# A change to a kernel

A Trainium2 kernel in raw Bass. Each change is traced through the code before it is run; then its result is given, and at the end why.

## The inputs

The reference program's inputs, by name, type and shape:

~~~text
x: float32 [3125, 64]
src: int32 [53125]
dst: int32 [53125]
edge_attr_64: float32 [53125, 64]
edge_weight: float32 [53125]
node_vec1: float32 [3125, 1]
node_vec1_n2: float32 [3125, 1]
L1_gnn_qTrans: float32 [64, 64]
L1_gnn_kTrans: float32 [64, 64]
L1_gnn_vTrans: float32 [64, 64]
L2_gnn_W_self: float32 [64, 64]
L2_gnn_b_self: float32 [64]
L2_gnn_W_neigh: float32 [64, 64]
L2_gnn_b_neigh: float32 [64]
L3_gnn_ps_w: float32 [1, 64]
~~~

## The kernel

This version passes the check below. Parts that the changes do not touch are left out, as marked.

~~~python
import concourse.bass as bass
from concourse import mybir
from contextlib import ExitStack
F32, F16, BF16, I32 = mybir.dt.float32, mybir.dt.float16, mybir.dt.bfloat16, mybir.dt.int32
SIZE = {F32: 4, I32: 4, F16: 2, BF16: 2}
ALU, ACT, AX = mybir.AluOpType, mybir.ActivationFunctionType, mybir.AxisListType
N, E, D = 3125, 53125, 64
P = 125
T = N // P
J = E // P
HEADS, HD = 4, D // 4
M1 = D + HEADS
TB = 7
NBANK = -(-T // TB)
K0, ALPHA, EPS = 10, 0.1, 1e-5
CJ = 25
ROUND = 12582912.0
L = 128
C = T + 1
Q = T * C
QT = -(-Q // L)
GSCALE = 4096.0
HSCALE = 2048.0
PSCALE = 4096.0
CH = 4
NCH = -(-T // CH)
JT = J // T
JP = JT + 1
BT = 5
W2 = 2 * C
JH = 9
TA = 14
AG = [4] * 6 + [2]
KG = [14, 12]
SU = 5
OW = L
CP = C // 2
CH2 = CP * L
TOP_W, TOP_CJ, TOP_N, NTOP = 3, 4, 5, 6
HALF = (T + 1) // 2
SPLIT = [(0, 120), (120, P)]
def graph_net(nc, x, src, dst, edge_attr, edge_weight, cj, ci,
              wq, wk, wv, w_self, b_self, w_neigh, b_neigh, ps_w, out):
    ctx = ExitStack()
    with ctx:
        def sb(name, shape, dt=F32):
            return ctx.enter_context(nc.sbuf_tensor(name, shape, dt))
        def sem(name):
            return ctx.enter_context(nc.semaphore(name))
        g_table = nc.dram_tensor("g_table", [N, D], F32).ap()
        kv_table = nc.dram_tensor("kv_table", [N, 2 * D], F32).ap()
        slot_rows = nc.dram_tensor("slot_rows", [3, Q * L], BF16).ap()
        w_table = nc.dram_tensor("w_table", [L * Q, 2], F32).ap()
        ohd_table = nc.dram_tensor("ohd_table", [T, L, CP * OW * 2], BF16).ap()
        ohs_table = nc.dram_tensor("ohs_table", [T, L, CP * OW * 2], BF16).ap()
        oht_table = nc.dram_tensor("oht_table", [T, L, 2 * CH2], BF16).ap()
        edge_place = nc.dram_tensor("edge_place", [E, 3], F32).ap()
# ... lines 58 to 62 left out
        turn_row = h_room[:, 0:CH2].bitcast(BF16).rearrange("p (u x) -> p u x", u=2)
# ... lines 64 to 70 left out
        sls_h = sb("sls_h", [L, Q], F16)
# ... lines 72 to 103 left out
            def __init__(self, at=0):
                self.at = at
# ... lines 106 to 130 left out
        def adj_oh_words(g, e, n):
            at = (2 * g + e) * KG[0] * OW // 2
            return hl_room[:, at:at + n * OW // 2].bitcast(BF16)
# ... lines 134 to 138 left out
        ohs_half = [w.rearrange("p (a r b) -> p a r b", a=n // 2, b=2) for w, n in zip(ohs_words, KG)]
# ... lines 140 to 220 left out
        parts2 = cv([P, T, 2, D], F16)
        def pairs(lanes, n):
            return lanes.rearrange("p (a b) -> p a b", b=2).unsqueeze(2).to_broadcast([L, n // 2, OW, 2])
        def nodes(n):
            return rep2[:, :, :].unsqueeze(1).to_broadcast([L, n // 2, OW, 2])
        ps = ctx.enter_context(nc.psum_tensor("ps", [L, 8, 512], F32))
        acc = ps[:, 2:2 + NBANK, :]
        EA_BLOCKS = -(-CJ * D // L)
        EA_GROUPS = [(c, a, min(4, EA_BLOCKS - a)) for c in range(J // CJ) for a in range(0, EA_BLOCKS, 4)]
        EA_RUN, EA_FLAG, EA_STD, EA_SORT = 8, 40, 44, 48
        EA_BETWEEN = (48, 50, 52, 54, 57, 59, 62, 64)
        EARLY = EA_FLAG // 4
        ea_v = edge_attr.rearrange("(p j) f -> p (j f)", p=P)
        class Sems(dict):
            def __missing__(self, name):
                self[name] = sem(name)
                return self[name]
        S = Sems()
        block = ctx.enter_context(nc.Block())
        PASSES = ["deg"] + ["l0"] * K0 + ["l1", "l2", "l3"]
        WIDTH = {"deg": 1, "l0": D, "l1": M1, "l2": D, "l3": D}
        GROUPS = {"l1": [2] * (C // 2), "l2": [6, 6, 6, 8], "l3": [6, 6, 6, 8]}
        BY_VEC, BY_ACT = 3, 1
        RING = 6
        BANKS = [0, 1, 6, 7]
        TURN = [(t, min(4, T - t)) for t in range(0, T, 4)]
        WAYS = "vavavav"
        PLAN = []
# ... lines 249 to 254 left out
        def turn(g):
            return sum(p[1] == PLAN[g][1] for p in PLAN[:g + 1])
        def made_by(g):
            return sum(p[0][2:] == "_x" for p in PLAN[:g + 1])
        def fill(layer, emit_h, emit_x):
            for g, (name, owner, first, n) in enumerate(PLAN):
                if name[:2] != layer:
                    continue
                if g >= len(BANKS):
                    nc.tensor.wait_ge(S["taken_" + PLAN[g - len(BANKS)][1]], turn(g - len(BANKS)))
                if name == layer + "_x":
                    h = PLAN.index(next(p for p in PLAN if p[0] == layer + "_h" and p[2] <= first < p[2] + p[3]))
                    nc.tensor.wait_ge(S["taken_" + PLAN[h][1]], turn(h))
                for k in range(n):
                    last = (emit_x if name == layer + "_x" else emit_h)(first + k, k, BANKS[g % len(BANKS)])
                last.then_inc(S["bank_full"], 1)
        def take(eng, me, layer, copy_h, use_x):
            for g, (name, owner, first, n) in enumerate(PLAN):
                if name == layer + "_h" and owner == me:
                    eng.wait_ge(S["bank_full"], g + 1)
                    copy_h(first, n, BANKS[g % len(BANKS)]).then_inc(S["taken_" + me], 1)
                if name == layer + "_x" and use_x is not None:
                    eng.wait_ge(S["bank_full"], g + 1)
                    if me == "v":
                        use_x(first, n, BANKS[g % len(BANKS)], made_by(g)).then_inc(S["taken_v"], 1)
                    else:
                        use_x(first, n, BANKS[g % len(BANKS)]).then_inc(S["high_made"], 1)
        def path(eng):
            eng.wait_ge(S["flag_ready"], 1)
            return eng.value_load(flag[0:1, 0:1], min_val=0, max_val=1)
        def one_hots_kept(eng):
            for u in range(2):
                for half in range(2):
                    eng.wait_ge(S[f"ohd_out{u}{half}"], 16 * ((T + 1 - u) // 2))
        LAST = 4
        KEPT = [0, 1, 2, 4]
        def kept_part(k):
            return sum(k >= a for a in KEPT) - 1
        ROOMS = 2
        SPREAD = 2
        def bank_of(m, q):
            return m + 4 if m < SPREAD and q % 2 else m
        def arrived(p, name, q, t, of=4):
            had = len(range(q, T, of)) if p == "l3" else 0
            return S[f"{name}{q}"], 16 * had + (t * 4 + (16 - 4 * (t % 4 if type(t) is int else q)))
        def tile_steps(eng, body, start=LAST, by=2):
            last = LAST
            for s in range(start):
                body(s, s % by, [k for k in range(last + 1) if k <= s])
            while (T - start) % by:
                body(start, start % by, range(last + 1))
                start += 1
            with eng.Fori(0, (T - start) // by) as i:
                for u in range(by):
                    body(i * by + (start + u), (start + u) % by, range(last + 1))
            for s in range(T, T + last):
                body(s, s % by, [k for k in range(last + 1) if s - k < T])
        def quad_steps(eng, body, start):
            last = LAST
            for s in range(start):
                body(s, s % 4, [k for k in range(last + 1) if k <= s], (s - 4) // 2)
            with eng.Fori(0, (T - start) // 4) as i:
                for u in range(4):
                    body(i * 4 + (start + u), (start + u) % 4, range(last + 1), i * 2 + (start + u - 4) // 2)
            for s in range(T, T + last):
                body(s, s % 4, [k for k in range(last + 1) if s - k < T], (s - 4) // 2)
        @block.sync
        def _(sp):
# ... lines 323 to 325 left out
            sp.wait_ge(S["psw2_clear"], 1)
            with nc.allow_non_contiguous_dma("two columns of the edge projection"):
                for e in range(2):
                    sp.dma_start(psw2[e * D:(e + 1) * D, CJ - 1 + e:CJ + e], ps_w.rearrange("o f -> f o")).then_inc(S["psw2_in"], 16)
# ... lines 330 to 341 left out
            sp.dma_start(w_table.rearrange("(r q) c -> r (q c)", r=L), blank).then_inc(S["w_cleared"], 16)
            with nc.allow_non_contiguous_dma("node vectors of one column"):
                sp.dma_start(cjs[:, :], cj.rearrange("(t p) o -> p (t o)", p=P)).then_inc(S["par_in"], 16)
                sp.dma_start(cis[:, :], ci.rearrange("(t p) o -> p (t o)", p=P)).then_inc(S["par_in"], 16)
            way = path(sp)
            def load_rows():
                sp.sem_inc(S["l1_ohT"], ROOMS)
                sp.sem_inc(S["l1_first"], ROOMS)
                def row(room, tab, d):
                    return sp.dma_start(room, slot_rows[tab, bass.ds(d * (C * L), C * L)].partition_broadcast(L))
                def body(d, par, on):
                    if 0 in on:
                        for e, tab in enumerate((1, 2)):
                            sp.wait_ge(S["l1_first" if e == 0 else "l1_ohT"], d + 1)
                            row(rows_l1[e][:, par], tab, d).then_inc(S[f"l1_row{e}{par}"], 16)
                    if 4 in on:
                        sp.wait_ge(S["l1_scat"], d - 3)
                        sp.dma_start(ohd_words[:, par], ohs_table[bass.ds(d - 4, 1)].rearrange("t p x -> p (t x)")
                                     ).then_inc(S[f"l1_ohd{par}"], 16)
                tile_steps(sp, body)
                sp.wait_ge(S["l1_ohT"], T + ROOMS)
            def load_one_hots(p):
                ng = len(GROUPS[p])
                def turned(d, q):
                    sp.dma_start(oht[q], oht_table[bass.ds(d, 1)].rearrange("t p x -> p (t x)")).then_inc(S[f"oht_in{q}"], 16)
                def odd(d, q):
                    sp.dma_start(odd_words[q // 2], ohd_table[bass.ds(d, 1)].rearrange("t p x -> p (t x)")).then_inc(S[f"odd_in{q}"], 16)
                def kept(k):
                    sp.dma_start(kept_ohd[:, k], ohd_table[2 * k]).then_inc(S[f"kept{kept_part(k)}"], 16)
                def body(d, q, on):
                    if 0 in on and not (type(d) is int and d < 4):
                        sp.wait_ge(S[p + "_gath"], (d - 1) * ng)
                        turned(d, q)
                    if 3 in on and q % 2 == 0 and not (type(d) is int and d < 8):
                        sp.wait_ge(S[p + "_scat"], d - 4)
                        odd(d - 3, (q + 1) % 4)
# ... lines 378 to 389 left out
                odd(3, 3)
                tile_steps(sp, body, 9, 4)
            def store_out():
                sp.wait_ge(S["out_ready"], 1)
                for a, b in SPLIT:
                    sp.dma_start(out.rearrange("(t p) f -> p t f", p=P)[a:b], xs[a:b, :, :]).then_inc(S["out_in"], 16)
                sp.wait_ge(S["out_in"], 32)
            with sp.If(way < 1):
                for a, b in SPLIT:
                    sp.dma_start(edge_place.rearrange("(p j) c -> p (j c)", p=P)[a:b], place[a:b].rearrange("p j c -> p (j c)")
                                 ).then_inc(S["place_out"], 16)
                sp.wait_ge(S["place_out"], 32)
                for a, b in ((0, 80), (80, BT * JT)):
                    sp.dma_start(placed[a:b], edge_place.rearrange("(b r p) c -> r b (p c)", r=BT * JT, p=P)[a:b]).then_inc(S["place_back"], 16)
                sp.wait_ge(S["rowT_ready"], 6)
                for e in range(3):
                    full = Q // L
                    sp.dma_start(slot_rows[e, 0:full * L * L].rearrange("(c q r) -> q c r", q=L, r=L),
                                 rowT[:, e, 0:full, :]).then_inc(S["rows_out"], 16)
                    sp.dma_start(slot_rows[e, full * L * L:Q * L].rearrange("(q r) -> q r", r=L),
                                 rowT[0:Q - full * L, e, full, :]).then_inc(S["rows_out"], 16)
                def keep_one_hots(d, u, at):
                    for half in range(2):
                        a = sum(KG[:half]) * OW
                        sp.wait_ge(S["adj_oh"], at + (2 * half + 2))
                        sp.dma_start(ohd_table[bass.ds(d, 1), :, a:a + KG[half] * OW].rearrange("t p x -> p (t x)"), dst_words[u][half]
                                     ).then_inc(S[f"ohd_out{u}{half}"], 16)
                with sp.Fori(0, T // 2) as i:
                    for u in range(2):
                        keep_one_hots(i * 2 + u, u, i * 8 + u * 4)
                keep_one_hots(T - 1, 0, (T - 1) * 4)
                sp.wait_ge(S["rows_out"], 96)
                sp.wait_ge(S["base_ready"], 1)
                sp.wait_ge(S["hl_ready"], NCH)
                def turn_half(t, half):
                    sp.wait_ge(S[f"turn_out{half}"], t * 16 + 16)
                    sp.dma_start(turn_row[:, half], slot_rows[0, bass.ds(t * (C * L) + half * CH2, CH2)].partition_broadcast(L)).then_inc(S[f"turn_in{half}"], 16)
                def keep_half(t, half):
                    a = sum(KG[:half]) * OW
                    sp.wait_ge(S["ohs_made"], t * 2 + (half + 1))
                    sp.dma_start(ohs_table[bass.ds(t, 1), :, a:a + KG[half] * OW].rearrange("t p x -> p (t x)"), ohs_words[half]
                                 ).then_inc(S[f"ohs_out{half}"], 16)
                    sp.wait_ge(S["turn_made"], t * 2 + (half + 1))
                    sp.dma_start(oht_table[bass.ds(t, 1), :, half * CH2:(half + 1) * CH2].rearrange("t p x -> p (t x)"), turn_row[:, half]
                                 ).then_inc(S[f"turn_out{half}"], 16)
                turn_half(0, 0)
                with sp.Fori(0, T - 1) as t:
                    turn_half(t, 1)
                    keep_half(t, 0)
                    turn_half(t + 1, 0)
                    keep_half(t, 1)
                turn_half(T - 1, 1)
                keep_half(T - 1, 0)
                keep_half(T - 1, 1)
                for half in range(2):
                    sp.wait_ge(S[f"turn_out{half}"], 16 * (T + 1))
                for half in range(2):
                    sp.wait_ge(S[f"ohs_out{half}"], 16 * (T + 1))
                for a, b in SPLIT:
                    sp.dma_start(xs[a:b, :, :], x.rearrange("(t p) f -> p t f", p=P)[a:b]).then_inc(S["x_back"], 16)
                sp.wait_ge(S["rows_out"], 96)
                sp.wait_ge(S["l0_done"], 1)
                load_rows()
                one_hots_kept(sp)
                sp.wait_ge(S["l1_agg"], 1)
                load_one_hots("l2")
                sp.wait_ge(S["l2_scat"], T + 2)
                load_one_hots("l3")
                store_out()
            with sp.Else():
                sp.dma_start(g_src, src.rearrange("(p j) -> p j", p=P)).then_inc(S["g_in"], 16)
                sp.dma_start(g_dst, dst.rearrange("(p j) -> p j", p=P)).then_inc(S["g_in"], 16)
                sp.dma_start(g_w, edge_weight.rearrange("(p j) -> p j", p=P)).then_inc(S["g_in"], 16)
                for c in range(J // CJ):
                    if c >= 2:
                        sp.wait_ge(S["g_ea_used"], c - 1)
                    sp.dma_start(ea[:, c % 2], ea_v[:, c * CJ * D:(c + 1) * CJ * D]).then_inc(S[f"g_ea_in{c % 2}"], 16)
                for n in range(K0):
                    sp.wait_ge(S["table_ready"], n + 1)
                    sp.dma_start(g_table.rearrange("(t p) f -> p t f", p=P), h[:, :, :]).then_inc(S["table_in"], 16)
                sp.wait_ge(S["table_ready"], K0 + 1)
                sp.dma_start(kv_table.rearrange("(t p) f -> p t f", p=P), kvs[:, :, D:]).then_inc(S["table_in"], 16)
                sp.dma_start(g_table.rearrange("(t p) f -> p t f", p=P), kvs[:, :, 0:D]).then_inc(S["table_in"], 16)
                sp.wait_ge(S["table_ready"], K0 + 2)
                sp.dma_start(g_table.rearrange("(t p) f -> p t f", p=P), h[:, :, :]).then_inc(S["table_in"], 16)
                sp.wait_ge(S["table_ready"], K0 + 3)
                sp.dma_start(g_table.rearrange("(t p) f -> p t f", p=P), h[:, :, :]).then_inc(S["table_in"], 16)
                store_out()
        @block.gpsimd
        def _(pool):
# ... lines 480 to 504 left out
            def gathers(n, p):
                k = 2 if p == "l1" else 1
                pool.wait_ge(S["table_in"], 16 * (n if p == "l0" else n + 1))
                with pool.Fori(0, J) as j:
                    pool.wait_ge(S["idx_ready"], n * J + 1 + j)
                    pool.sem_inc(S["gather_turn"], 1)
                    if p == "l1":
                        pool.indirect_dma_start(rows, None, kv_table, bass.IndirectOffsetOnAxis(idx_s, 0)).then_inc(S[f"gathered{n // 2}"], 16)
                        pool.indirect_dma_start(rows_q, None, g_table, bass.IndirectOffsetOnAxis(idx_d, 0)).then_inc(S[f"gathered{n // 2}"], 16)
                    else:
                        pool.indirect_dma_start(rows[:, 0:D], None, g_table, bass.IndirectOffsetOnAxis(idx_s, 0)).then_inc(S[f"gathered{n // 2}"], 16)
            with pool.If(way < 1):
                pool.wait_ge(S["pa_ready"], 1)
                pool.wait_ge(S["w_cleared"], 16)
                pool.wait_ge(S["wpa_ready"], 1)
                assert EARLY * CJ % SU == 0
                for g in range(J // SU):
                    if g * SU == EARLY * CJ:
# ... lines 523 to 531 left out
                pool.dma_start(wsl, w_table.rearrange("(r q) c -> r q c", r=L)).then_inc(S["wsl_in"], 16)
            with pool.Else():
                pool.wait_ge(S["g_free"], 1)
                pool.iota(node_i, pattern=[[1, N]], base=0, channel_multiplier=0).then_inc(S["g_pool"], 1)
                pool.memset(zeros, 0.0).then_inc(S["g_pool"], 1)
                for n in range(K0):
                    gathers(n + 1, "l0")
                gathers(K0 + 1, "l1")
                gathers(K0 + 2, "l2")
                gathers(K0 + 3, "l3")
        @block.scalar
        def _(act):
            def squares(n):
                for k, (a, b) in enumerate(((0, HALF), (HALF, T))):
                    act.wait_ge(S["centred"], 2 * n + k + 1)
                    act.activation(base[:, a:b, :], h[:, a:b, :], ACT.Square).then_inc(S["squared"], 1)
            def std_of_var(n):
                act.wait_ge(S["var_ready"], n)
                act.activation(std[:, :], var[:, :], ACT.Sqrt).then_inc(S["std_ready"], 1)
            def edge_layer(p):
                groups = GROUPS[p]
                ng = len(groups)
                m1 = 2 * M1 if p == "l1" else 2 * D
                if p == "l1":
# ... lines 556 to 561 left out
                    def rows(a, b):
                        for m in range(a, b):
                            act.wait_ge(S["l1_gath"], (s - 1) * ng + (2 * ng + m + 1))
                            if m == 0:
                                act.wait_ge(S["l1_val"], s)
                            act.activation(G1[:, 1 - par, 2 * m:2 * m + 2, :],
                                           ps[:, m % RING, 0:2 * 3 * D].rearrange("p (c f) -> p c f", c=2),
                                           ACT.Copy).then_inc(S["l1_rows"], 1)
# ... lines 570 to 603 left out
            def load_features(c):
                for a, b in SPLIT:
                    act.dma_start(ea_in[a:b, c % 2], ea_v[a:b, c * CJ * D:(c + 1) * CJ * D]).then_inc(S[f"ea_in{c % 2}"], 16)
            def turned_logits(c):
                act.wait_ge(S["ea_dot"], 4 * (c + 1))
                act.activation(zT[:, c], ps[0:CJ + 1, 7, 0:P], ACT.Copy).then_inc(S["z_turned"], 1)
            def turned_features(a, b):
                for g in range(a, b):
                    c, first, n = EA_GROUPS[g]
                    act.wait_ge(S["ea_T"], g + 1)
                    if g >= 2:
                        act.wait_ge(S["ea_dot"], g - 1)
                    act.activation(eaT[:, g % 2, 0:n * P], ps[:, 5 + g % 2, 0:n * P], ACT.Copy).then_inc(S["ea_turned"], 1)
                    if first + n == EA_BLOCKS and c + 2 < J // CJ:
                        load_features(c + 2)
                    if first == 0 and c and c != EARLY:
                        turned_logits(c - 1)
# ... lines 621 to 628 left out
            def turned_h(layer, to, x):
                take(act, "a", layer, lambda t, n, b: act.activation(
                    to[0:D, t:t + n, :], ps[0:D, b, 0:n * P].rearrange("p (t n) -> p t n", t=n), ACT.Copy), x)
            def chunks(i):
                for u in range(2):
                    for c in range(NCH):
                        n = u * NCH + c
                        act.wait_ge(S["mains"], i * (2 * NCH) + (n + 1))
                        act.wait_ge(S["combined"], i * (2 * NCH) + (n + 1))
                        w = min(CH, T - CH * c) * P
                        act.activation(part[:, n % 2, 0, 0:w], ps[:, c, 0:w], ACT.Copy, scale=1 / PSCALE).then_inc(S["part_high"], 1)
            with act.If(way < 1):
# ... lines 641 to 656 left out
                with act.Fori(0, T) as d:
# ... lines 658 to 662 left out
                    act.activation(adj[:, T - 1, bass.ds(d * P, P)], ps[0:P, 6, 0:P], ACT.Copy)
                    act.activation(spill[:, bass.ds(d, 1), :].rearrange("p s d -> p (s d)"), ps[0:P, 6, P:2 * P], ACT.Copy).then_inc(S["adj_taken"], 1)
                std_of_var(2)
                act.wait_ge(S["g_ready"], 1)
# ... lines 667 to 709 left out
        def _(vec):
            steps = [0]
            def step(ins):
                steps[0] += 1
                ins.then_inc(S["vec_step"], 1)
                vec.wait_ge(S["vec_step"], steps[0])
            class Chain:
                def __init__(self, name):
                    self.name, self.n = name, 0
                def __call__(self, ins, at=None):
                    self.n += 1
                    ins.then_inc(S[self.name], 1)
                    vec.wait_ge(S[self.name], self.n if at is None else at + self.n)
            def per_node(v):
                return v[:, :].unsqueeze(2).to_broadcast([P, T, D])
            n_norms = [0]
            def std_from_act():
                n_norms[0] += 1
                vec.wait_ge(S["std_ready"], n_norms[0])
            def first_norm():
                step(vec.tensor_reduce(mean[:, :], xs[:, :, :], AX.X, ALU.add))
                step(vec.tensor_scalar(mean[:, :], mean[:, :], 1.0 / D, None, ALU.mult))
                step(vec.tensor_tensor(h[:, :, :], xs[:, :, :], per_node(mean), ALU.subtract))
                step(vec.tensor_tensor(base[:, :, :], h[:, :, :], h[:, :, :], ALU.mult))
                step(vec.tensor_reduce(var[:, :], base[:, :, :], AX.X, ALU.add))
                vec.tensor_scalar(var[:, :], var[:, :], 1.0 / D, EPS, ALU.mult, ALU.add).then_inc(S["var_ready"], 1)
                std_from_act()
                step(vec.reciprocal(rstd[:, :], std[:, :]))
                step(vec.scalar_tensor_tensor(h[:, :, :], h[:, :, :], 0.0, per_node(rstd), ALU.max, ALU.mult))
# ... lines 739 to 759 left out
            def gather_aggregate(p):
# ... lines 761 to 763 left out
                with vec.Fori(0, J) as j:
                    vec.wait_ge(S["scattered"], b + j + 1)
                    here, there, here_f = (g_src, g_dst, g_srcf) if p == "l1" else (g_dst, g_src, g_dstf)
                    vec.tensor_copy(idx_d, here[:, bass.ds(j, 1)])
                    vec.tensor_copy(idx_s, there[:, bass.ds(j, 1)]).then_inc(S["idx_ready"], 1)
                    vec.tensor_scalar(hit, node_f, here_f[:, bass.ds(j, 1)], None, ALU.is_equal).then_inc(S["hit_ready"], 1)
                    if p == "deg":
                        vec.memset(msg[:, 0:1], 1.0).then_inc(S["msg_ready"], 1)
                    else:
                        vec.wait_ge(S[f"gathered{n // 2}"], (16 * J if n % 2 and n > 1 else 0) + k + j * k)
                    if p == "l0":
                        vec.tensor_copy(msg[:, 0:D], rows[:, 0:D]).then_inc(S["msg_ready"], 1)
                    if p == "l2":
                        vec.tensor_scalar(msg[:, 0:D], rows[:, 0:D], g_w[:, bass.ds(j, 1)], None, ALU.mult).then_inc(S["msg_ready"], 1)
                    if p == "l3":
                        vec.tensor_scalar(msg[:, 0:D], rows[:, 0:D], g_pa[:, bass.ds(j, 1)], None, ALU.mult).then_inc(S["msg_ready"], 1)
                    if p == "l1":
                        vec.tensor_tensor(qk, rows[:, 0:D], rows_q, ALU.mult).then_inc(S["qk_step"], 1)
# ... lines 782 to 796 left out
            def turned_h(layer, to, x):
                take(vec, "v", layer, lambda t, n, b: vec.tensor_copy(
                    to[0:D, t:t + n, :], ps[0:D, b, 0:n * P].rearrange("p (t n) -> p t n", t=n)), x)
            def low_qkv(t, n, b, made):
                vec.wait_ge(S["high_made"], made)
                return vec.tensor_tensor(parts[:, t:t + n, 1, :], ps[0:P, b, 0:n * 3 * D].rearrange("p (t n) -> p t n", t=n),
                                         parts[:, t:t + n, 0, :], ALU.subtract)
            def self_and_low(t, n, b, made):
                both = ps[0:P, b, 0:n * 2 * D].rearrange("p (t n) -> p t n", t=n)
                vec.wait_ge(S["high_made"], made)
                vec.tensor_tensor(xs[:, t:t + n, :], xs[:, t:t + n, :], both[:, :, 0:D], ALU.add)
                return vec.tensor_tensor(parts2[:, t:t + n, 1, :], both[:, :, D:], parts2[:, t:t + n, 0, :], ALU.subtract)
            def copied_qkv(t, n, b, made):
                return vec.tensor_copy(kvs[:, t:t + n, :], ps[0:P, b, 0:n * 3 * D].rearrange("p (t n) -> p t n", t=n))
            def self_and_neighbours(t, n, b, made):
                both = ps[0:P, b, 0:n * 2 * D].rearrange("p (t n) -> p t n", t=n)
                vec.tensor_tensor(xs[:, t:t + n, :], xs[:, t:t + n, :], both[:, :, 0:D], ALU.add)
                return vec.tensor_copy(h[:, t:t + n, :], both[:, :, D:])
# ... lines 815 to 821 left out
                def ohT_of(s, par, e):
                    if e == 0:
                        vec.wait_ge(S["l1_gath"], s * ng + ng)
                    vec.wait_ge(S[f"l1_row{e}{par}"], s * 8 + (16 - 8 * par))
                    vec.tensor_scalar(ohT[:, par, e], rows_l1[e][0:P, par], lane[0:P, :], None, ALU.is_equal
                                      ).then_inc(S["l1_ohT" if e else "l1_first"], 1)
# ... lines 828 to 954 left out
            def degree_norm():
                vec.tensor_copy(var[:, :], deg[:, :]).then_inc(S["var_ready"], 1)
                std_from_act()
                vec.reciprocal(rdeg[:, :], deg[:, :])
                step(vec.reciprocal(norm[:, :], std[:, :]))
            def attention_sum():
                step(vec.tensor_tensor(h[:, :, :].rearrange("p t (a d) -> p t a d", a=HEADS),
                                       agg[:, 0:T, 0:D].rearrange("p t (a d) -> p t a d", a=HEADS),
                                       agg[:, 0:T, D:M1].unsqueeze(3).to_broadcast([P, T, HEADS, HD]), ALU.mult))
                step(vec.tensor_tensor(xs[:, :, :], xs[:, :, :], h[:, :, :], ALU.add))
            def add_sums():
                step(vec.tensor_tensor(h[:, :, :], agg[:, 0:T, 0:D], per_node(coef), ALU.mult))
                step(vec.tensor_tensor(xs[:, :, :], xs[:, :, :], h[:, :, :], ALU.add))
            before = steps[0], n_norms[0]
            with vec.If(way < 1):
# ... lines 970 to 1011 left out
                def column(c):
                    return ps[0:P, c, 0:J].rearrange("p (t k) -> p t k", k=JT)
# ... lines 1014 to 1018 left out
                def sort_tile(t, par):
                    def over(tab, n):
                        return tab[:, bass.ds(t, 1), :].rearrange("p t (a b) -> p (t a) b", b=2).unsqueeze(2).to_broadcast([P, JP // 2, n, 2])
                    def numbers(n):
                        return rep2[0:P, 0:n, :].unsqueeze(1).to_broadcast([P, JP // 2, n, 2])
                    vec.wait_ge(S["to_slot"], t + 1)
                    vec.tensor_tensor(hit_col, numbers(W2), over(col_c, W2), ALU.is_equal).then_inc(S["hit_col"], 1)
                    vec.wait_ge(S["sorted"], t + 1)
                    vec.tensor_tensor(to_lane[par], numbers(L), over(lane_c, L), ALU.is_equal).then_inc(S["to_lane"], 1)
                    vec.wait_ge(S["hit_col"], t + 1)
                    vec.tensor_tensor(to_col[par], hit_col, over(load_c, W2), ALU.mult).then_inc(S["to_slot"], 1)
                vec.sem_inc(S["to_slot"], 1)
                with vec.Fori(0, T // 2) as i:
                    for u in range(2):
                        sort_tile(i * 2 + u, u)
# ... lines 1034 to 1043 left out
                fast(vec.tensor_scalar(sl, sl, -1.0, None, ALU.add))
                fast(vec.tensor_scalar(bits, sl, -1.0, None, ALU.is_equal))
                fast(vec.tensor_tensor(dl, dl, bits, ALU.subtract))
                vec.tensor_copy(sl_h[:, :], sl)
                vec.tensor_copy(dl_h[:, :], dl)
                for tab, tab_s in ((sl, sl_s), (dl, dl_s)):
                    by_tile = tab[:, :].rearrange("p (d c) -> p c d", c=C)
                    vec.tensor_copy(tab_s[:, :, 0:T], by_tile[:, 0:T, :])
                    fast(vec.tensor_copy(tab_s[:, :, T], by_tile[:, T, :]))
                fast(vec.tensor_copy(sls_h[:, :].rearrange("p (s c) -> p s c", c=C), sl_s))
                vec.sem_inc(S["slots_ready"], 1)
                def one_hots(d, half, u, out=None):
                    c, n = sum(KG[:half]), KG[half]
                    vec.tensor_tensor(src_oh[half], nodes(n), pairs(sl_h[:, bass.ds(d * C + c, n)], n), ALU.is_equal).then_inc(S["adj_oh"], 1)
                    if out is not None:
                        vec.wait_ge(S[f"ohd_out{u}{half}"], out)
                    vec.tensor_tensor(dst_oh[u][half], nodes(n), pairs(dl_h[:, bass.ds(d * C + c, n)], n), ALU.is_equal).then_inc(S["adj_oh"], 1)
                vec.wait_ge(S["pa_ready"], 2)
                one_hots(0, 0, 0)
                one_hots(0, 1, 0)
                def next_tile(i, u, out):
                    vec.wait_ge(S["adj_used"], i + 1)
                    one_hots(i + 1, 0, 1 - u, out)
                    vec.wait_ge(S["adj_mm"], i * 7 + 14)
                    one_hots(i + 1, 1, 1 - u, out)
                next_tile(0, 0, None)
                next_tile(1, 1, 16)
                with vec.Fori(0, (T - 3) // 2) as i:
                    for u in range(2):
                        next_tile(i * 2 + (u + 2), u, i * 16 + (16 + 16 * u))
# ... lines 1074 to 1079 left out
                fast(vec.tensor_scalar(coef[:, :], norm[:, :], GSCALE, None, ALU.mult))
                fast(vec.tensor_tensor(h[:, :, :], h[:, :, :], per_node(coef), ALU.mult))
                vec.sem_inc(S["g_ready"], 1)
                one_hots_kept(vec)
                fast(vec.tensor_copy(hl[0:P, 0, :, 0:D], h[:, :, :]))
                fast(vec.tensor_tensor(hl[0:P, 0, :, D:], h[:, :, :], hl[0:P, 0, :, 0:D], ALU.subtract))
                fast(vec.tensor_scalar(coef[:, :], rdeg[:, :], (1 - ALPHA) * PSCALE, None, ALU.mult))
                vec.wait_ge(S["rows_out"], 96)
                fast(vec.memset(part[:, :, :, CH * P:], 0.0))
                vec.sem_inc(S["mains_taken"], NCH)
                vec.sem_inc(S["hl_ready"], NCH)
                vec.sem_inc(S["sums_read"], 1)
                vec.wait_ge(S["base_ready"], 1)
                def low_sums(i, n):
                    c = n % NCH
                    w = min(CH, T - CH * c) * P
                    vec.wait_ge(S["part_high"], i * (2 * NCH) + (n + 1))
                    vec.scalar_tensor_tensor(part[:, n % 2, 1, 0:w], ps[:, c, 0:w], 1 / PSCALE, part[:, n % 2, 0, 0:w],
                                             ALU.mult, ALU.subtract).then_inc(S["mains_taken"], 1)
                def new_nodes(i, n, last):
                    u, c = n // NCH, n % NCH
                    k = min(CH, T - CH * c)
                    t = slice(CH * c, CH * c + k)
                    turned = ps[0:P, 7, 0:k * D].rearrange("p (t f) -> p t f", t=k)
                    to = h[:, t, :] if last else h_new[:, 0:k, :]
                    if last and c == 0:
                        for half in range(2):
                            vec.wait_ge(S[f"turn_out{half}"], 16 * (T + 1))
                    vec.wait_ge(S["combined"], i * (2 * NCH) + (n + 3))
                    vec.wait_ge(S["hl_ready"], i * (2 * NCH) + (n + NCH))
                    vec.tensor_tensor(to, turned, coef[:, t].unsqueeze(2).to_broadcast([P, k, D]), ALU.mult
                                      ).then_inc(S["sums_read"], 1)
                    vec.wait_ge(S["sums_read"], i * (2 * NCH) + (n + 2))
                    vec.tensor_tensor(to, to, base[:, t, :], ALU.add).then_inc(S["g_step"], 1)
                    vec.wait_ge(S["g_step"], i * (4 * NCH) + (2 * n + 1))
                    vec.tensor_copy(hl[0:P, 1 - u, t, 0:D], to).then_inc(S["g_step"], 1)
                    vec.wait_ge(S["g_step"], i * (4 * NCH) + (2 * n + 2))
                    vec.tensor_tensor(hl[0:P, 1 - u, t, D:], to, hl[0:P, 1 - u, t, 0:D], ALU.subtract
                                      ).then_inc(S["hl_ready"], 1)
                def scatter_one_hots(t, k):
                    j, half = k // 2, k % 2
                    c, n = sum(KG[:half]), KG[half]
                    vec.wait_ge(S[f"ohs_out{half}"], (t + j) * 16 + 16)
                    vec.tensor_tensor(ohs_half[half], nodes(n), pairs(sls_h[:, bass.ds((t + j) * C + c, n)], n), ALU.is_equal
                                      ).then_inc(S["ohs_made"], 1)
                def gather_one_hots(t, k):
                    j, half = k // 2, k % 2
                    vec.wait_ge(S[f"turn_in{half}"], (t + j) * 16 + 16)
                    vec.tensor_scalar(turn_row[:, half], turn_row[:, half], lane[:, :], None, ALU.is_equal).then_inc(S["turn_made"], 1)
                for half in range(2):
                    vec.sem_inc(S[f"ohs_out{half}"], 16)
                    vec.sem_inc(S[f"turn_out{half}"], 16)
                def two_iterations(i, more):
                    for n in range(2 * NCH):
                        u, c = n // NCH, n % NCH
                        turn = c == NCH - 1
                        if turn:
                            new_nodes(i, n, not more and u == 1)
                        if more or n + 1 < 2 * NCH:
                            low_sums(i, n + 1)
                        if not turn:
                            new_nodes(i, n, not more and u == 1)
                        if c != NCH - 2:
                            k = u * (NCH - 1) + (c if c < NCH - 2 else c - 1)
                            if more or k < 2 * T - STAGED * (K0 // 2 - 1):
                                scatter_one_hots(i * (STAGED // 2), k)
                                gather_one_hots(i * (STAGED // 2), k)
                STAGED = 2 * (NCH - 1)
                low_sums(0, 0)
                with vec.Fori(0, K0 // 2 - 1) as i:
                    two_iterations(i, True)
                two_iterations(K0 // 2 - 1, False)
                vec.wait_ge(S["hl_ready"], (K0 + 1) * NCH)
                vec.sem_inc(S["l0_done"], 1)
                vec.wait_ge(S["x_back"], 32)
                fast(vec.tensor_scalar(coef[:, :], std[:, :], 1.0 / GSCALE, None, ALU.mult))
                fast(vec.tensor_tensor(h[:, :, :], h[:, :, :], per_node(coef), ALU.mult))
                step(vec.tensor_tensor(xs[:, :, :], xs[:, :, :], h[:, :, :], ALU.add))
                layer_norm(0)
                turned_h("l1", hT, low_qkv)
                vec.sem_inc(S["parts_ready"], 1)
                edge_layer("l1", fast)
                fast(vec.tensor_scalar(agg[:, 0:T, D:M1], agg[:, 0:T, D:M1], 1 / GSCALE, 1e-8, ALU.mult, ALU.add))
                fast(vec.reciprocal(agg[:, 0:T, D:M1], agg[:, 0:T, D:M1]))
                fast(vec.tensor_scalar(agg[:, 0:T, D:M1], agg[:, 0:T, D:M1], backs[0:P, 0:1], None, ALU.mult))
                attention_sum()
                layer_norm(1)
                vec.wait_ge(S["ones_rows"], 1)
                turned_h("l2", hT2, self_and_low)
                vec.sem_inc(S["parts_ready"], 1)
                vec.wait_ge(S["wsl_in"], 16)
                edge_layer("l2", fast)
                fast(vec.tensor_scalar(coef[:, :], rdeg[:, :], backs[0:P, 1:2], None, ALU.mult))
                add_sums()
                layer_norm(2, cjs)
                vec.wait_ge(S["last_high"], 1)
                fast(vec.scalar_tensor_tensor(parts2[:, :, 1, :], h, fits[0:P, TOP_CJ:TOP_CJ + 1], parts2[:, :, 0, :], ALU.mult, ALU.subtract))
                vec.sem_inc(S["parts_ready"], 1)
                edge_layer("l3", fast)
                fast(vec.tensor_scalar(coef[:, :], cis[:, :], backs[0:P, 2:3], None, ALU.mult))
                add_sums()
                vec.sem_inc(S["out_ready"], 1)
            steps[0], n_norms[0] = before
            with vec.Else():
                gen = Chain("gen_step")
                vec.sem_inc(S["g_free"], 1)
                vec.sem_inc(S["scattered"], 1)
                vec.sem_inc(S["w2_ready"], 1)
                first_norm()
# ... lines 1189 to 1205 left out
                gen(vec.tensor_scalar(coef[:, :], norm[:, :], 1 - ALPHA, None, ALU.mult))
                for it in range(K0):
                    vec.tensor_tensor(h[:, :, :], h[:, :, :], per_node(norm), ALU.mult).then_inc(S["table_ready"], 1)
                    gather_aggregate("l0")
# ... lines 1210 to 1240 left out
        def _(pe):
            passes = [0]
            def gather_aggregate(p):
# ... lines 1244 to 1247 left out
                for q in range(NBANK):
                    pe.matmul(acc[0:P, q, :], zeros[:, 0:P], zeros, start=True, stop=True)
                with pe.Fori(0, J) as j:
                    pe.wait_ge(S["msg_ready"], b + 1 + j)
                    pe.wait_ge(S["hit_ready"], b + 1 + j)
# ... lines 1253 to 1258 left out
            def attention_inputs():
                pe.wait_ge(S["h_ready"], 1)
                fill("l1", lambda t, k, b: pe.transpose(ps[0:D, b, k * P:(k + 1) * P], h[:, t, :], ident[0:P, 0:P]),
                     lambda t, k, b: pe.matmul(ps[0:P, b, k * 3 * D:(k + 1) * 3 * D], hT[:, t, :], wqkv[:, :], start=True, stop=True))
            def layer2_inputs(n):
                pe.wait_ge(S["h_ready"], n)
                pe.wait_ge(S["ones_rows"], 1)
                fill("l2", lambda t, k, b: pe.transpose(ps[0:D, b, k * P:(k + 1) * P], h[:, t, :], ident[0:P, 0:P]),
                     lambda t, k, b: pe.matmul(ps[0:P, b, k * 2 * D:(k + 1) * 2 * D], hT2[:, t, :], w2[:, :], start=True, stop=True))
            def edge_layer(p, n_parts):
                groups = GROUPS[p]
                ng = len(groups)
                w = 3 * D if p == "l1" else D
                m1 = 2 * M1 if p == "l1" else 2 * D
# ... lines 1273 to 1275 left out
                def gather1(t, par, m, c, n):
# ... lines 1277 to 1280 left out
                    for k in range(c, c + n):
                        o = (k - c) * w
                        for i in range(2):
                            rhs = parts[:, k, i, D:3 * D] if k < T else \
                                parts[:, bass.ds(t, 1), i, D:3 * D].rearrange("p t f -> p (t f)")
                            pe.matmul(ps[:, m % RING, o:o + 2 * D], ohT[:, par, 0, k * L:(k + 1) * L], rhs,
                                      start=(i == 0), stop=(i == 1))
# ... lines 1288 to 1308 left out
                def scatter1(t, par):
                    pe.wait_ge(S[f"l1_ohd{par}"], t * 8 + (16 - 8 * par))
                    pe.wait_ge(S["l1_low"], t + 3)
                    pe.wait_ge(S["l1_sums"], t + 1)
                    for k in range(C):
                        last = pe.matmul(ps[:, RING + par, 0:m1], ohd[par][:, k // 2, :, k % 2], msg1[:, par, k, :],
                                         start=(k == 0), stop=(k == C - 1))
                    last.then_inc(S["l1_scat"], 1)
# ... lines 1317 to 1332 left out
                def layer1(s, par, on):
                    c = 0
                    for m, n in enumerate(groups):
                        if 1 in on:
                            gather1(s - 1, 1 - par, m, c, n)
                        if 4 in on and m == RING - 1:
                            scatter1(s - 4, par)
                        c += n
                def layer23(s, q, on, pair_no):
                    if 4 in on:
                        scatter23(s - 4, q, pair_no)
                    c = 0
                    for m, n in enumerate(groups):
                        if 1 in on:
                            gather23(s - 1, (q + 3) % 4, m, c, n)
                        c += n
# ... lines 1349 to 1354 left out
            def edge_turn(g):
                c, first, n = EA_GROUPS[g]
                if first == 0:
                    pe.wait_ge(S[f"ea_in{c % 2}"], 32 * (c // 2 + 1))
                if g >= 2:
                    pe.wait_ge(S["ea_turned"], g - 1)
                for k in range(n):
                    w = min(L, CJ * D - (first + k) * L)
                    last = pe.transpose(ps[0:w, 5 + g % 2, k * P:(k + 1) * P], ea_in[:, c % 2, (first + k) * L:(first + k) * L + w],
                                        ident[0:P, 0:P])
                last.then_inc(S["ea_T"], 1)
            def edge_dot(g):
                c, first, n = EA_GROUPS[g]
                pe.wait_ge(S["ea_turned"], g + 1)
                if first == 0 and c:
                    pe.wait_ge(S["z_turned"], c)
                for k in range(n):
                    block = first + k
                    w = min(L, CJ * D - block * L)
                    at = CJ - 1 - 2 * block
                    last = pe.matmul(ps[0:CJ + 1, 7, 0:P], psw2[0:w, at:at + CJ + 1], eaT[0:w, g % 2, k * P:(k + 1) * P],
                                     start=(block == 0), stop=(block == EA_BLOCKS - 1))
                last.then_inc(S["ea_dot"], 1)
            def edge_logits(a, b):
                for g in range(a, b):
                    edge_turn(g)
                    if g and g != EA_FLAG:
                        edge_dot(g - 1)
# ... lines 1383 to 1417 left out
                def sort_tile(t, par, early, late):
                    pe.wait_ge(S["to_slot"], t + 2)
                    pe.wait_ge(S["to_lane"], t + 1)
                    for k in range(JT):
                        first, bank = early if k < JH else late
                        o = first * C if bank == 3 else (first - (TA - 1)) * C
                        last = pe.matmul(ps[:, bank, bass.ds(o, W2)], to_lane[par][:, k // 2, :, k % 2], to_col[par][:, k // 2, :, k % 2],
                                         start=False, stop=True, skip_group_check=True)
                    last.then_inc(S["sorted"], 1)
                def sort_tiles(first, n, bank):
                    with pe.Fori(0, n // 2) as i:
                        for u in range(2):
                            sort_tile(i * 2 + (first + u), (first + u) % 2, (i * 2 + (first + u - 1), bank), (i * 2 + (first + u), bank))
# ... lines 1431 to 1457 left out
                    def degree(k):
                        half, at = (0, k) if k < KG[0] else (1, k - KG[0])
                        return pe.matmul(ps[:, 7, bass.ds(d, 1)], dst_oh[u][half][:, at // 2, :, at % 2], ones_b[:, :], start=(k == 0), stop=(k == C - 1))
# ... lines 1461 to 1482 left out
                def combine(n, odd, c):
                    pe.wait_ge(S["mains_taken"], n + (NCH + 1))
                    pe.wait_ge(S["sums_read"], n + 1)
                    for k in range(min(CH, T - CH * c)):
                        for e in range(2):
                            last = pe.matmul(ps[:, 7, k * D:(k + 1) * D], part[:, odd, e, k * P:k * P + L], pair[:, :],
                                             start=(e == 0), stop=(e == 1))
                    last.then_inc(S["combined"], 1)
# ... lines 1491 to 1532 left out
_INS = ['x', 'src', 'dst', 'edge_attr_64', 'edge_weight', 'node_vec1', 'node_vec1_n2', 'L1_gnn_qTrans',
        'L1_gnn_kTrans', 'L1_gnn_vTrans', 'L2_gnn_W_self', 'L2_gnn_b_self', 'L2_gnn_W_neigh',
        'L2_gnn_b_neigh', 'L3_gnn_ps_w']
def kernel(**inputs):
# ... lines 1537 to 1542 left out
    for name in _INS:
        a = _np.ascontiguousarray(inputs[name])
        arrays[f"in_{name}_dram"] = a
        args.append(nc.dram_tensor(f"in_{name}_dram", a.shape, _mybir.dt.from_np(a.dtype), kind="ExternalInput").ap())
    args.append(nc.dram_tensor("out_dram", (N, D), F32, kind="ExternalOutput").ap())
# ... lines 1548 to 1551 left out
~~~

## The check

Each version is built for the chip and then run in the instruction-level simulator with its race detector on. The run must end, and the outputs must be finite and agree with the reference within bounds. A version can fail by a data race, a semaphore race, a deadlock, NaN or inf, wrong values, a read of memory that it has not written, or a refusal by the build. The simulator fills memory that was never written with NaN and refuses most reads of bytes that still belong to an earlier tile. The race detector takes semaphore waits and drains, with what follows from them, as order. Queue order serves between TensorE's matmuls and transposes, except in the row-tile case below; on another engine it does not order a compute instruction's write after an earlier compute instruction's read, whatever the distance. It also counts as data races, when nothing orders them, two engines on one PSUM bank and 32-partition quadrant, reads included; two matmuls from different row tiles of one tiling mode into one bank and quadrant; and two Pool instructions in which different Q7 cores both read or both write the same 16 partitions, the cores being counted from each operand's start partition. A wait on an engine's compute instruction covers its earlier compute instructions. Most reads of SBUF or PSUM bytes last written under another tensor's name are refused, padding included.

## Change 1, to the kernel above

~~~diff
--- before.py
+++ after.py
@@ -426,12 +426,12 @@
                     sp.dma_start(turn_row[:, half], slot_rows[0, bass.ds(t * (C * L) + half * CH2, CH2)].partition_broadcast(L)).then_inc(S[f"turn_in{half}"], 16)
                 def keep_half(t, half):
                     a = sum(KG[:half]) * OW
+                    sp.wait_ge(S["turn_made"], t * 2 + (half + 1))
+                    sp.dma_start(oht_table[bass.ds(t, 1), :, half * CH2:(half + 1) * CH2].rearrange("t p x -> p (t x)"), turn_row[:, half]
+                                 ).then_inc(S[f"turn_out{half}"], 16)
                     sp.wait_ge(S["ohs_made"], t * 2 + (half + 1))
                     sp.dma_start(ohs_table[bass.ds(t, 1), :, a:a + KG[half] * OW].rearrange("t p x -> p (t x)"), ohs_words[half]
                                  ).then_inc(S[f"ohs_out{half}"], 16)
-                    sp.wait_ge(S["turn_made"], t * 2 + (half + 1))
-                    sp.dma_start(oht_table[bass.ds(t, 1), :, half * CH2:(half + 1) * CH2].rearrange("t p x -> p (t x)"), turn_row[:, half]
-                                 ).then_inc(S[f"turn_out{half}"], 16)
                 turn_half(0, 0)
                 with sp.Fori(0, T - 1) as t:
                     turn_half(t, 1)
@@ -1116,15 +1116,13 @@
                     vec.wait_ge(S["g_step"], i * (4 * NCH) + (2 * n + 2))
                     vec.tensor_tensor(hl[0:P, 1 - u, t, D:], to, hl[0:P, 1 - u, t, 0:D], ALU.subtract
                                       ).then_inc(S["hl_ready"], 1)
-                def scatter_one_hots(t, k):
-                    j, half = k // 2, k % 2
+                def scatter_one_hots(t, half):
                     c, n = sum(KG[:half]), KG[half]
-                    vec.wait_ge(S[f"ohs_out{half}"], (t + j) * 16 + 16)
-                    vec.tensor_tensor(ohs_half[half], nodes(n), pairs(sls_h[:, bass.ds((t + j) * C + c, n)], n), ALU.is_equal
+                    vec.wait_ge(S[f"ohs_out{half}"], t * 16 + 16)
+                    vec.tensor_tensor(ohs_half[half], nodes(n), pairs(sls_h[:, t * C + c:t * C + c + n], n), ALU.is_equal
                                       ).then_inc(S["ohs_made"], 1)
-                def gather_one_hots(t, k):
-                    j, half = k // 2, k % 2
-                    vec.wait_ge(S[f"turn_in{half}"], (t + j) * 16 + 16)
+                def gather_one_hots(t, half):
+                    vec.wait_ge(S[f"turn_in{half}"], t * 16 + 16)
                     vec.tensor_scalar(turn_row[:, half], turn_row[:, half], lane[:, :], None, ALU.is_equal).then_inc(S["turn_made"], 1)
                 for half in range(2):
                     vec.sem_inc(S[f"ohs_out{half}"], 16)
@@ -1139,14 +1137,14 @@
                             low_sums(i, n + 1)
                         if not turn:
                             new_nodes(i, n, not more and u == 1)
-                        if c != NCH - 2:
-                            k = u * (NCH - 1) + (c if c < NCH - 2 else c - 1)
-                            if more or k < 2 * T - STAGED * (K0 // 2 - 1):
-                                scatter_one_hots(i * (STAGED // 2), k)
-                                gather_one_hots(i * (STAGED // 2), k)
-                STAGED = 2 * (NCH - 1)
+                        if (2 * i + u, c) in STAGES:
+                            k = STAGES.index((2 * i + u, c))
+                            gather_one_hots(k // 2, k % 2)
+                            scatter_one_hots(k // 2, k % 2)
+                STAGES = [(it, c) for it in range(K0 - 1) for c in range(NCH) if c != NCH - 2 and (c != 2 or it % 2 == 0)]
+                assert len(STAGES) == 2 * T
                 low_sums(0, 0)
-                with vec.Fori(0, K0 // 2 - 1) as i:
+                for i in range(K0 // 2 - 1):
                     two_iterations(i, True)
                 two_iterations(K0 // 2 - 1, False)
                 vec.wait_ge(S["hl_ready"], (K0 + 1) * NCH)
~~~

### Trace

1. Diff, in order.
 - SP `keep_half`: the `turn_made` wait and the `oht_table` store (`turn_out{half}`) now precede the `ohs_made` wait and the `ohs_table` store (`ohs_out{half}`).
 - VectorE `scatter_one_hots(t, half)` and `gather_one_hots(t, half)`: the tile is now a Python integer, and `sls_h` is sliced statically.
 - VectorE `two_iterations`: a `STAGES` list picks the places for the one-hot work, gather runs before scatter, and `STAGED` goes.
 - VectorE outer loop: `vec.Fori(0, K0 // 2 - 1)` becomes a Python `range`.

2. Constants: T = 25, C = 26, NCH = 7, K0 = 10, KG = [14, 12], CH2 = 13·128 = 1664, Q = 650.

3. Are the `STAGES` count and order right? `it` runs 0..8 and `c` runs 0..6 without 5; `c` = 2 counts only for even `it`. Even iterations give 0,1,2,3,4,6, which is six places; odd ones give 0,1,3,4,6, which is five. Five evens and four odds make 30 + 20 = 50 = 2·T, so the assert holds. The loop visits `n = u*7 + c` upwards for i = 0..4, so (2i+u, c) comes in list order and each place is visited once. k = 0 at (0,0), k = 6 at (1,0), k = 25 at (4,3), k = 49 at (8,6). Tile and half are k // 2 and k % 2: (0,0), (3,0), (12,1), (24,1). Every half of every tile is produced once, in ascending order.

4. Do the names resolve at build? `two_iterations` closes over `STAGES`, which is assigned before the first call. The comprehension has its own `it` and `c`. `i` is an integer in every call, so the tuple test is plain Python. The printed uses of `STAGED` have all gone with the hunk.

5. Slice bounds: the largest tile and half read `24*26+14` to `24*26+26`, which is 638 to 650 = Q. `pairs` gets n = 14 or 12, both even, and the dtype and step are unchanged. In bounds and legal for VectorE.

6. What does the lost `Fori` take with it? `low_sums` and `new_nodes` waits are linear in `i`, so i = 0..3 as integers give the same values as the register did. For example `part_high` at i = 3, n = 13 waits for 42 + 14 = 56. Nothing in the `Fori` itself orders another engine. `two_iterations(4, False)` was already a call with an integer. For `n = 13` with `more` true, `low_sums(i, 14)` waits on `i*14 + 15`, with `n % 2` = 0 and `c` = 0, the same place as before.

7. Can SP and VectorE block each other? VectorE puts 16 into each `ohs_out` and `turn_out` first.
 - First trips: SP `turn_half(0,0)` needs `turn_out0` ≥ 16 and loads; `turn_half(0,1)` likewise. VectorE gather (0,0) needs `turn_in0` ≥ 16 and makes `turn_made` 1; scatter needs `ohs_out0` ≥ 16 and makes `ohs_made` 1. SP `keep_half(0,0)` needs `turn_made` 1, then `ohs_made` 1. `turn_half(1,0)` needs `turn_out0` ≥ 32, from the store just issued. Gather (0,1) needs only the load issued earlier. `keep_half(0,1)` needs 2 and 2.
 - Middle, t = 12: gather (12,0) needs `turn_in0` ≥ 208, the thirteenth load, which SP issues after `keep_half(11,0)` and ahead of `keep_half(11,1)`. Scatter (12,0) needs `ohs_out0` ≥ 208, that is the twelve stores of tiles 0..11; `keep_half(11,0)` has all it needs from earlier VectorE work.
 - Last: `keep_half(24,1)` needs `turn_made` ≥ 50 and `ohs_made` ≥ 50, from k = 49.
 Both queues follow the same order, and every wait points backwards. No cycle.

8. The final write of `h`: `turn_row` lies in `h_room`. `new_nodes` with `last and c == 0` runs at iteration 9 and waits for both `turn_out` at 16·26 = 416. Place 49 is at iteration 8, c = 6, ahead of it on VectorE, so SP can finish tile 24. The wait covers the last `oht_table` store, which reads `turn_row`, so overwriting `h` is ordered. If the list had included iteration 9 this wait would have hung; it stops at 8.

9. Are buffers reused safely within the ring? `turn_row[:, half]` is reloaded only after `turn_out{half}` ≥ 16t+16, and VectorE compares it in place only after the full `turn_in{half}` count. `ohs_half[half]` is rewritten only after `ohs_out{half}` ≥ 16t+16. The Trainium skill's DMA page says that only the full increment of 16 means all data has landed, and that DMAs on one queue are not ordered; here each half has its own semaphore and one DMA in flight on it. For half 0, the load t+1 is issued after the `turn_out` wait for store t, which itself follows VectorE's wait on load t, so no wait can be met by a different increment. `ohs_out{half}` store t+1 follows `ohs_made` of a scatter that itself waited for store t. Ordered.

10. Does swapping scatter and gather lose an order? SP waits separately on `turn_made` and `ohs_made` for the same count, and each is attached to its own producer. The two instructions write different buffers, as far as printed; `sls_h`, `rep2` and `lane` are only read there. VectorE needs no order between the two.

11. The work now ends at iteration 8, c = 6, where it used to end at c = 1. Does a later user of these bytes start too soon? SP waits for all `turn_out` and `ohs_out` at 416 before loading `xs`, then for `l0_done` before `load_rows` reads `ohs_table`. VectorE passes `x_back` ≥ 32 before the layer norm and anything after it, which follows those SP waits. The rooms under `ohs_words` and any loads by other engines in left-out lines are not visible and no fault is inferred there. The counters that PE waits for (`mains_taken`, `sums_read`, `hl_ready`) keep their increments.

12. The `h_new` reuse: `hl_ready` ≥ i·14 + n + 7 before each write covers the preceding subtract and its earlier reads. The moved one-hot instructions supplied no part of this.

13. Forecast: the places number exactly 50, order and counts agree on both sides, and no ordering wait vanishes. The riskiest change is tile 24's second half, made as late as iteration 8, c = 6, just ahead of the overwrite of `h`; `vec.wait_ge(S[f"turn_out{half}"], 16 * (T + 1))` closes it. What remains is room sharing in left-out lines. A pass is expected.

Verdict before the run: it passes the check (chance of passing: 90 in 100).

### Result

The version passed the check.

## Why change 1 passed

A near version deadlocked:

~~~text
DeadlockException: Deadlock detected!
simulate(): machine quiescent with 40 timeline(s) still parked — deadlock:
  core 0 I-15529: parked on SemWait { wait: SyncWait { sync_type: semaphore, id: 124, ant_name: Some("ohs_made"), wait_mode: sem_ge_reg, wait_value: None, wait_reg: Some("SP_tmp_193") }, receive_overhead_ns: 0 }
  core 0 I-1985: parked on SemWait { wait: SyncWait { sync_type: semaphore, id: 129, ant_name: Some("l0_done"), wait_mode: sem_ge_imm, wait_value: Some(1), wait_reg: None }, receive_overhead_ns: 8 }
[cut]
~~~

From that version to this one (the hunks that bear on the fault; 2 others are left out):

~~~diff
--- before.py
+++ after.py
@@ -1140,12 +1138,12 @@
                         if not turn:
                             new_nodes(i, n, not more and u == 1)
-                        if c in STAGES:
-                            k = u * len(STAGES) + STAGES.index(c)
-                            scatter_one_hots(i * len(STAGES), k)
-                            gather_one_hots(i * len(STAGES), k)
-                STAGES = (0, 1, 3, 4, 6)
-                assert K0 * len(STAGES) == 2 * T
+                        if (2 * i + u, c) in STAGES:
+                            k = STAGES.index((2 * i + u, c))
+                            gather_one_hots(k // 2, k % 2)
+                            scatter_one_hots(k // 2, k % 2)
+                STAGES = [(it, c) for it in range(K0 - 1) for c in range(NCH) if c != NCH - 2 and (c != 2 or it % 2 == 0)]
+                assert len(STAGES) == 2 * T
                 low_sums(0, 0)
-                with vec.Fori(0, K0 // 2 - 1) as i:
+                for i in range(K0 // 2 - 1):
                     two_iterations(i, True)
                 two_iterations(K0 // 2 - 1, False)
~~~

The riskiest place is the last iteration. There `new_nodes` with `last and c == 0` waits for `turn_out0` and `turn_out1` to reach 16·(25+1) = 416, because it is about to overwrite `h`, whose room holds `turn_row`. Those counts come from SP's stores of all 25 tiles, and each store needs VectorE's gather first. All 50 halves must therefore be issued on VectorE before iteration 9, c = 0. `for it in range(K0 - 1)` ends the list at (8, 6), and the assert confirms 50 places.

The near version spread `STAGES = (0, 1, 3, 4, 6)` over all ten iterations, so only 45 halves came before iteration 9. At that point `turn_out0` can reach at most 16 + 23·16 = 384 and `turn_out1` 368. VectorE's wait for 416 precedes the five missing places on its own queue. SP in turn is parked on `ohs_made`, by the code in `keep_half(22, 1)`, which needs 46. The other printed wait, `l0_done`, is raised only after the iterations. VectorE's own parked line is likely among those cut.

The deciding rule is from the code: an engine's queue cannot pass a wait whose increments depend on its own later instructions. The kernel before the change ended its places at iteration 8, c = 1, by `k < 2 * T - STAGED * (K0 // 2 - 1)`.

The trace in hindsight. The forecast was right. Step 8 decided it: it named the wait for 416 ahead of the overwrite of `h` and said the list "stops at 8"; the near version, whose places ran into iteration 9, hung as that step foretold. Recounted: 50 places; k = 25 at (4, 3), k = 49 at (8, 6); `turn_in0` 208 for tile 12; `part_high` 56 at i = 3, n = 13.

Step 11 rested on left-out lines for the rooms under `ohs_words` and other engines' loads. The pass settles that doubt for the simulator's check; a run on a chip is not run.

To carry over. When work is respread over later iterations of a loop, count how many of its pieces the engine has issued before each wait in that loop that needs all of them to be finished.
